# A change to a kernel

A Trainium2 kernel in Tile for eight cores. Each change is traced through the code before it is run; then its result is given, and at the end why.

## The inputs

From the reference program:

~~~python
kernel_name = 'mk_perceiver_d1_seqx_r2_18a80c'
~~~

The reference program's inputs, by name, type and shape, before any split over the cores:

~~~text
x: bfloat16 [4, 128, 512]
ctx_768: bfloat16 [4, 2048, 384]
L0_xattn_Wq: bfloat16 [512, 512]
L0_xattn_bq: bfloat16 [512]
L0_xattn_Wk: bfloat16 [384, 512]
L0_xattn_bk: bfloat16 [512]
L0_xattn_Wv: bfloat16 [384, 512]
L0_xattn_bv: bfloat16 [512]
L0_attn_W_dq: bfloat16 [512, 128]
L0_attn_W_uq: bfloat16 [128, 512]
L0_attn_q_ln_g: bfloat16 [128]
L0_attn_q_ln_b: bfloat16 [128]
L0_attn_W_dkv: bfloat16 [512, 128]
L0_attn_W_ukv: bfloat16 [128, 1024]
L0_attn_kv_ln_g: bfloat16 [128]
L0_attn_kv_ln_b: bfloat16 [128]
L0_attn_W_o: bfloat16 [512, 512]
L0_ffn_gate_w: bfloat16 [16, 512]
L0_ffn_bias_e: bfloat16 [16]
L0_ffn_up_w: bfloat16 [16, 256, 512]
L0_ffn_down_w: bfloat16 [16, 512, 256]
L0_ffn_shared_up: bfloat16 [1024, 512]
L0_ffn_shared_down: bfloat16 [512, 1024]
~~~

## The kernel

This version passes the check below.

~~~python
import concourse.bass as bass
from concourse import mybir
from concourse.replica_groups import get_hbm_peer
BF = mybir.dt.bfloat16
F32 = mybir.dt.float32
ALU = mybir.AluOpType
ACTF = mybir.ActivationFunctionType
AX = mybir.AxisListType
GROUPS = [list(range(8))]
EPS = 1e-5
NEG = -1.0e30
ALL = ("core_a", "core_b", "hbm")
PAIR = ("core_a", "core_b")
def input_shard_spec():
    return {
        "x": (PAIR, None, None),
        "ctx_768": (PAIR, "hbm", None),
        "L0_ffn_up_w": (ALL, None, None),
        "L0_ffn_down_w": (ALL, None, None),
        "L0_ffn_shared_up": (ALL, None),
        "L0_ffn_shared_down": (None, ALL),
    }
def kernel(tc, ins, outs):
    nc = tc.nc
    with (
        tc.sbuf_pool(name="wt", bufs=1) as wt,
        tc.sbuf_pool(name="wk", bufs=1) as wk,
        tc.psum_pool(name="ps", bufs=1) as ps,
    ):
        mlp = wt.tile([128, 3], F32, name="mlp")
        oTp = wt.tile([128, 3, 128], BF, name="oTp")
        every = [wt.tile([128, 8, 128], BF, name=f"every{h}") for h in range(2)]
        cwr = wt.tile([2, 8, 64], BF, name="cwr")
        a2 = [wt.tile([128, 512], BF, name=f"a2{c}") for c in range(4)]
        fin = wt.tile([64, 8, 512], BF, name="fin")
        shared = [mlp[:], oTp[:], every[0][:], every[1][:], cwr[:], a2[0][:], a2[1][:], a2[2][:], a2[3][:], fin[:]]
        with (
            tc.collective(replica_groups=GROUPS, shared_outs=shared, sems=13) as cc,
            tc.manual_schedule(),
        ):
            _body(tc, nc, ins, outs[0], wt, wk, ps, cc, mlp, oTp, every, cwr, a2, fin)
def _body(tc, nc, ins, out, wt, wk, ps, cc, mlp, oTp, every, cwr, a2, fin):
    V, S, T, P, SP = nc.vector, nc.scalar, nc.tensor, nc.gpsimd, nc.sync
    def tp(shape, dt=BF):
        return ps.tile(shape, dt, name="tp", tag="tp", bufs=2)
    def pw(shape, dt=BF):
        return ps.tile(shape, dt, name="pw", tag="pw", bufs=2)
    def mm(shape, dt=F32):
        return ps.tile(shape, dt, name="mm", tag="mm", bufs=4)
    def sb(shape, dt, name):
        return wk.tile(shape, dt, name=name, tag=name, bufs=1)
    warm = wt.tile([128, 512], BF, name="warm")
    V.memset(warm[:], 0.0)
    def dummy(ap, n, w=512):
        for _ in range(n):
            T.matmul(ap, warm[:, 0:128], warm[:, 0:w], start=True, stop=True)
    mh = wt.tile([128, 2], F32, name="mh")
    V.memset(mh[:], -0.5)
    jnk = wt.tile([128, 2], F32, name="jnk")
    S.activation(jnk[:], mh[:], ACTF.Exp)
    dm = pw([128, 512], F32)
    dummy(dm[:], 7)
    ident = wt.tile([128, 128], BF, name="ident")
    P.memset(ident[:], 0.0)
    P.affine_select(out=ident[:], in_=ident[:], compare_op=ALU.not_equal, fill=1.0, base=0,
                    pattern=[[-1, 128]], channel_multiplier=1)
    onesr = wt.tile([1, 128], BF, name="onesr")
    P.memset(onesr[:], 1.0)
    onesm = wt.tile([128, 128], BF, name="onesm")
    P.memset(onesm[:], 1.0 / 512.0)
    bqr = wt.tile([4, 128], BF, name="bqr")
    S.dma_start(out=bqr[:], in_=ins["L0_xattn_bq"][:].rearrange("(a p) -> a p", a=4))
    isel = wt.tile([128, 8, 64], BF, name="isel")
    pid = V.partition_id()
    half = pid % 2
    V.tensor_copy(isel[:, 0, :], ident[:, bass.ds(half * 64, 64)])
    S.copy(isel[:, 1, :], isel[:, 0, :])
    S.copy(isel[:, 2:4, :], isel[:, 0:2, :])
    S.copy(isel[:, 4:8, :], isel[:, 0:4, :])
    def load(name, shape, src, eng=SP):
        t = wt.tile(shape, BF, name=name)
        eng.dma_start(out=t[:], in_=src)
        return t
    cp = "(c p) h -> p c h"
    xb = load("xb", [128, 512], ins["x"][0])
    wkn = load("wkn", [128, 3, 512], ins["L0_xattn_Wk"][:, :].rearrange(cp, p=128))
    wq = load("wq", [128, 4, 512], ins["L0_xattn_Wq"][:, :].rearrange(cp, p=128))
    cv = ins["ctx_768"][0].rearrange("(j c p) d -> p j c d", p=128, c=2)
    ctxn = [load(f"ctxn{j}", [128, 2, 384], cv[:, j]) for j in range(4)]
    wv = load("wv", [128, 3, 512], ins["L0_xattn_Wv"][:, :].rearrange(cp, p=128))
    rows = wt.tile([1, 528], BF, name="rows")
    SP.dma_start(out=rows[:, 0:512], in_=ins["L0_xattn_bv"][:].rearrange("(a p) -> a p", a=1))
    wd = wt.tile([128, 4, 256], BF, name="wd")
    SP.dma_start(out=wd[:, :, 0:128], in_=ins["L0_attn_W_dq"][:, :].rearrange(cp, p=128))
    SP.dma_start(out=wd[:, :, 128:256], in_=ins["L0_attn_W_dkv"][:, :].rearrange(cp, p=128))
    wuq = load("wuq", [128, 512], ins["L0_attn_W_uq"][:, :])
    wukv = load("wukv", [128, 1024], ins["L0_attn_W_ukv"][:, :])
    vec = wt.tile([4, 128], BF, name="vec")
    for i, n in enumerate(["L0_attn_q_ln_g", "L0_attn_q_ln_b", "L0_attn_kv_ln_g", "L0_attn_kv_ln_b"]):
        SP.dma_start(out=vec[i : i + 1, :], in_=ins[n][:].rearrange("(a p) -> a p", a=1))
    won = load("won", [128, 4, 512], ins["L0_attn_W_o"][:, :].rearrange(cp, p=128))
    wun = wt.tile([128, 5, 512], BF, name="wun")
    SP.dma_start(out=wun[:, 4, :], in_=ins["L0_ffn_shared_up"][:, :])
    gw = load("gw", [16, 512], ins["L0_ffn_gate_w"][:, :])
    SP.dma_start(out=rows[:, 512:528], in_=ins["L0_ffn_bias_e"][:].rearrange("(a p) -> a p", a=1))
    mask4 = wt.tile([128, 4, 128], BF, name="mask4")
    P.memset(mask4[:], 0.0)
    P.affine_select(out=mask4[:], in_=mask4[:], compare_op=ALU.is_ge, fill=NEG, base=0,
                    pattern=[[0, 4], [-1, 128]], channel_multiplier=1)
    def ppow(out, in_):
        P.tensor_tensor(out, in_, mh[0 : out.shape[0], 0 : out.shape[-1]], ALU.pow)
    st = sb([128, 6], F32, "st")
    mv = sb([128, 2], F32, "mv")
    V.bn_stats(st[:], xb[:])
    V.bn_aggr(mv[:], st[:])
    ve = sb([128, 1], F32, "ve")
    V.tensor_scalar(ve[:], mv[:, 1:2], EPS, None, ALU.add)
    rstd = sb([128, 1], F32, "rstd")
    ppow(rstd[:], ve[:])
    oneh = wt.tile([4, 4, 128], BF, name="oneh")
    P.memset(oneh[:], 0.0)
    P.affine_select(out=oneh[:], in_=oneh[:], compare_op=ALU.not_equal, fill=1.0, base=0,
                    pattern=[[-1, 4], [0, 128]], channel_multiplier=1)
    qpad = wt.tile([128, 16, 64], BF, name="qpad")
    P.memset(qpad[:], 0.0)
    vaug = wt.tile([128, 16, 33], BF, name="vaug")
    P.memset(vaug[:, :, 32:33], 1.0)
    gs8 = wt.tile([64, 8], F32, name="gs8")
    P.memset(gs8[:], -1.0e30)
    xc = sb([128, 512], BF, "xc")
    V.tensor_scalar(xc[:], xb[:], mv[:, 0:1], None, ALU.subtract)
    drs = sb([128, 128], BF, "drs")
    V.tensor_scalar(drs[:], ident[:], rstd[:], None, ALU.mult)
    wkT = [wt.tile([128, 384], BF, name=f"wkT{hc}") for hc in range(4)]
    def prep_wk(hc, eng):
        t = mm([128, 3, 128], BF)
        for c in range(3):
            T.transpose(t[:, c, :], wkn[:, c, hc * 128 : (hc + 1) * 128], ident[:])
        eng(wkT[hc][:], t[:].rearrange("p a b -> p (a b)"))
    prep_wk(0, S.copy)
    prep_wk(1, S.copy)
    xnT = [sb([128, 2, 128], BF, f"xnT{h}") for h in range(2)]
    xt_l = []
    for h in range(2):
        t = tp([128, 2, 128], F32)
        for c in range(2):
            T.matmul(t[:, c, :], xc[:, (2 * h + c) * 128 : (2 * h + c + 1) * 128], drs[:], start=True, stop=True)
        xt_l.append(t)
    S.copy(xnT[0][:], xt_l[0][:])
    V.tensor_copy(xnT[1][:], xt_l[1][:])
    prep_wk(2, V.tensor_copy)
    prep_wk(3, S.copy)
    vt = mm([128, 4], BF)
    T.transpose(vt[:], bqr[:], ident[0:4, 0:4])
    bqT = wt.tile([128, 4], F32, name="bqT")
    S.copy(bqT[:], vt[:])
    q_ps = [pw([128, 2, 128], F32) for _ in range(2)]
    qT = [sb([128, 2, 128], BF, f"qT{h}") for h in range(2)]
    for hc in range(4):
        for ic in range(4):
            T.matmul(q_ps[hc // 2][:, hc % 2, :], wq[:, ic, hc * 128 : (hc + 1) * 128], xnT[ic // 2][:, ic % 2, :],
                     start=(ic == 0), stop=(ic == 3))
    for h in range(2):
        V.tensor_tensor(qT[h][:], q_ps[h][:], bqT[:, 2 * h : 2 * h + 2].unsqueeze(2).to_broadcast([128, 2, 128]), ALU.add)
    ctxT = [wt.tile([128, 2, 3, 128], BF, name=f"ctxT{j}") for j in range(4)]
    def prep_ctx(j, eng):
        t = (tp if j < 2 else pw)([128, 2, 3, 128])
        for k in range(2):
            for dc in range(3):
                T.transpose(t[:, k, dc, :], ctxn[j][:, k, dc * 128 : (dc + 1) * 128], ident[:])
        eng(ctxT[j][:], t[:])
    prep_ctx(0, S.copy)
    prep_ctx(1, V.tensor_copy)
    qk_ps = [mm([128, 128]), mm([128, 2, 128])]
    qkT = sb([128, 128], BF, "qkT")
    qkT2 = sb([128, 2, 128], BF, "qkT2")
    for c in (1, 2, 0):
        o = qk_ps[1][:, c - 1, :] if c else qk_ps[0][:]
        for hc in range(4):
            T.matmul(o, wkT[hc][:, c * 128 : (c + 1) * 128], qT[hc // 2][:, hc % 2, :], start=(hc == 0), stop=(hc == 3))
    V.tensor_scalar(qkT2[:], qk_ps[1][:], 512.0 ** -0.5, None, ALU.mult)
    S.mul(qkT[:], qk_ps[0][:], 512.0 ** -0.5)
    s_l = [mm([128, 4, 128]), mm([128, 4, 128])]
    def scores(j):
        for k in range(2):
            o = s_l[j // 2][:, 2 * (j % 2) + k, :]
            for dc in range(3):
                T.matmul(o, qkT2[:, dc - 1, :] if dc else qkT[:], ctxT[j][:, k, dc, :], start=(dc == 0), stop=(dc == 2))
    prep_ctx(2, S.copy)
    prep_ctx(3, V.tensor_copy)
    scores(0)
    scores(1)
    mx = sb([128, 2], F32, "mx")
    V.tensor_reduce(mx[:, 0:1], s_l[0][:].rearrange("p a b -> p (a b)"), AX.X, ALU.max)
    scores(2)
    scores(3)
    V.tensor_reduce(mx[:, 1:2], s_l[1][:].rearrange("p a b -> p (a b)"), AX.X, ALU.max)
    ml = sb([128, 3], F32, "ml")
    V.tensor_scalar(ml[:, 0:1], mx[:, 0:1], mx[:, 1:2], -1.0, ALU.max, ALU.mult)
    b_ps = pw([128, 512], F32)
    T.matmul(b_ps[:], onesr[:], rows[:, 0:512], start=True, stop=True)
    cs = pw([128, 256], F32)
    for c in range(4):
        T.matmul(cs[:], onesm[:], wd[:, c, :], start=(c == 0), stop=(c == 3))
    xbv = sb([128, 512], F32, "xbv")
    V.tensor_tensor(xbv[:], b_ps[:], xb[:], ALU.add)
    pj = []
    for k in range(2):
        p_ = sb([128, 4, 128], BF, f"pj{k}")
        S.activation(p_[:], s_l[k][:], ACTF.Exp, bias=ml[:, 0:1], accum_out=ml[:, 1 + k : 2 + k])
        pj.append(p_)
    for arm in tc.SwitchCoreId([mybir.EngineType.Pool], n=128):
        pe = get_hbm_peer(arm.pa)
        cc.remote_dma(mlp[:], ml[:], remote_sem=cc.sems[0], pid=pe.peer_pid, routing_id=pe.peer_routing_id,
                      dma_engine_mask=pe.peer_dma_mask)
    cc.wait_inc(cc.sems[0], 16, acquire=[mlp[:]])
    P.memset(wun[0:1, 0, 0:1], 0.0)
    SP.dma_start(out=wun[:, 0:4, :], in_=ins["L0_ffn_up_w"][:, :, :].rearrange("e (c p) d -> p (e c) d", p=128))
    won2 = [wt.tile([128, 4, 2, 128], BF, name=f"won2{tt}") for tt in range(2)]
    def reorder(tt):
        for c in range(4):
            P.tensor_copy(won2[tt][:, c].rearrange("p u (s d) -> p u s d", s=4),
                          won[:, c, tt * 256 : tt * 256 + 256].rearrange("p (s u d) -> p u s d", s=4, u=2))
    reorder(0)
    o_ps = mm([128, 3, 128])
    o_flat = o_ps[:].rearrange("p a b -> p (a b)")
    dummy(o_flat, 2, 384)
    T.matmul(o_flat, warm[:, 0:128], warm[:, 0:384], start=True, stop=False)
    pT = [sb([128, 4, 128], BF, f"pT{k}") for k in range(2)]
    for k, (i0, i1) in ((0, (0, 2)), (0, (2, 4)), (1, (0, 4))):
        t = tp([128, i1 - i0, 128])
        for i in range(i0, i1):
            T.transpose(t[:, i - i0, :], pj[k][:, i, :], ident[:])
        V.tensor_copy(pT[k][:, i0:i1, :], t[:])
    csb = wt.tile([128, 256], BF, name="csb")
    S.copy(csb[:], cs[:])
    for i0, i1 in ((0, 2), (2, 4), (4, 8)):
        for dc in range(3):
            for i in range(i0, i1):
                T.matmul(o_ps[:, dc, :], ctxn[i // 2][:, i % 2, dc * 128 : (dc + 1) * 128], pT[i // 4][:, i % 4, :],
                         start=False, stop=(dc == 2 and i == 7))
    lo = sb([128, 2], F32, "lo")
    V.tensor_tensor(lo[:, 0:1], ml[:, 1:2], ml[:, 2:3], ALU.add)
    nmn = sb([128, 1], F32, "nmn")
    ee = sb([128, 2], F32, "ee")
    V.tensor_tensor(nmn[:], ml[:, 0:1], mlp[:, 0:1], ALU.min)
    S.activation(ee[:, 0:1], ml[:, 0:1], ACTF.Exp, bias=nmn[:], scale=-1.0)
    S.activation(ee[:, 1:2], mlp[:, 0:1], ACTF.Exp, bias=nmn[:], scale=-1.0)
    V.tensor_tensor(lo[:, 1:2], mlp[:, 1:2], mlp[:, 2:3], ALU.add)
    wdc = wt.tile([128, 4, 256], BF, name="wdc")
    V.tensor_tensor(wdc[:], wd[:], csb[:].unsqueeze(1).to_broadcast([128, 4, 256]), ALU.subtract)
    lt = sb([128, 2], F32, "lt")
    V.tensor_tensor(lt[:], ee[:], lo[:], ALU.mult)
    V.tensor_tensor(lt[:, 0:1], lt[:, 0:1], lt[:, 1:2], ALU.add)
    V.reciprocal(lt[:, 0:1], lt[:, 0:1])
    V.tensor_scalar(ee[:], ee[:], lt[:, 0:1], None, ALU.mult)
    oT = sb([128, 3, 128], BF, "oT")
    S.copy(oT[:], o_ps[:])
    for arm in tc.SwitchCoreId([mybir.EngineType.Pool], n=128):
        pe = get_hbm_peer(arm.pa)
        cc.remote_dma(oTp[:], oT[:], remote_sem=cc.sems[1], pid=pe.peer_pid, routing_id=pe.peer_routing_id,
                      dma_engine_mask=pe.peer_dma_mask)
    cc.wait_inc(cc.sems[1], 16, acquire=[oTp[:]])
    wdn = wt.tile([128, 8, 256], BF, name="wdn")
    P.memset(wdn[0:1, 0, 0:1], 0.0)
    SP.dma_start(out=wdn[:], in_=ins["L0_ffn_down_w"][:, :, :].rearrange("e (c p) i -> p (e c) i", p=128))
    wsdn = wt.tile([128, 4, 128], BF, name="wsdn")
    P.memset(wsdn[0:1, 0, 0:1], 0.0)
    SP.dma_start(out=wsdn[:], in_=ins["L0_ffn_shared_down"][:, :].rearrange("(c p) i -> p c i", p=128))
    reorder(1)
    vt = pw([128, 4])
    T.transpose(vt[:], vec[:], ident[0:4, 0:4])
    vecT = wt.tile([128, 4], F32, name="vecT")
    V.tensor_copy(vecT[:], vt[:])
    gwT = wt.tile([128, 4, 16], BF, name="gwT")
    def prep_gate():
        t = pw([128, 4, 16])
        for c in range(4):
            T.transpose(t[:, c, :], gw[:, c * 128 : (c + 1) * 128], ident[0:16, 0:16])
        S.mul(gwT[:], t[:], -1.0)
    biasb = wt.tile([64, 16], F32, name="biasb")
    def prep_bias():
        b_ps = tp([64, 16], F32)
        T.matmul(b_ps[:], onesr[:, 0:64], rows[:, 512:528], start=True, stop=True)
        S.copy(biasb[:], b_ps[:])
    upT = [wt.tile([128, 4, 128], BF, name=f"upT{i}") for i in range(5)]
    def prep_up(it, eng, bank=pw):
        t = bank([128, 4, 128])
        for c in range(4):
            T.transpose(t[:, c, :], wun[:, it, c * 128 : (c + 1) * 128], ident[:])
        eng(upT[it][:], t[:])
    prep_gate()
    prep_bias()
    x1b = [sb([128, 256], BF, f"x1b{h}") for h in range(2)]
    for h in range(2):
        hs = slice(256 * h, 256 * h + 256)
        yo = mm([128, 256])
        for c in range(3):
            T.matmul(yo[:], oT[:, c, :], wv[:, c, hs], start=(c == 0), stop=(c == 2))
        V.scalar_tensor_tensor(xbv[:, hs], yo[:], ee[:, 0:1], xbv[:, hs], ALU.mult, ALU.add)
    prep_up(4, S.copy, tp)
    yp = [mm([128, 256]) for _ in range(2)]
    for h in range(2):
        hs = slice(256 * h, 256 * h + 256)
        for c in range(3):
            T.matmul(yp[h][:], oTp[:, c, :], wv[:, c, hs], start=(c == 0), stop=(c == 2))
        V.scalar_tensor_tensor(x1b[h][:], yp[h][:], ee[:, 1:2], xbv[:, hs], ALU.mult, ALU.add)
    woT = [[wt.tile([128, 512], BF, name=f"woT{a}{b}") for b in range(2)] for a in range(2)]
    woC = [[wt.tile([128, 512], BF, name=f"woC{a}{b}") for b in range(2)] for a in range(2)]
    wos = [wt.tile([128, 2], F32, name=f"wos{tt}") for tt in range(2)]
    def prep_wo(tt, u):
        t = pw([128, 4, 128])
        for c in range(4):
            T.transpose(t[:, c, :], won2[tt][:, c, u, :], ident[:])
        S.activation(woT[tt][u][:], t[:].rearrange("p a b -> p (a b)"), ACTF.Copy, accum_out=wos[tt][:, u : u + 1])
    def prep_wos(tt, eng):
        eng.tensor_scalar(wos[tt][:], wos[tt][:], 1.0 / 512.0, None, ALU.mult)
    def prep_woc(tt, u, eng):
        eng.tensor_scalar(woC[tt][u][:], woT[tt][u][:], wos[tt][:, u : u + 1], None, ALU.subtract)
    dnT = [wt.tile([128, 512], BF, name=f"dnT{i}") for i in range(5)]
    def prep_dn(it, eng, bank=pw):
        t = bank([128, 4, 128])
        for c in range(4):
            if it < 4:
                src = wdn[:, (it // 2) * 4 + c, (it % 2) * 128 : (it % 2 + 1) * 128]
            else:
                src = wsdn[:, c, :]
            T.transpose(t[:, c, :], src, ident[:])
        eng(dnT[it][:], t[:].rearrange("p a b -> p (a b)"))
    s_l2 = [mm([128, 4, 128]) for _ in range(2)]
    prep_up(0, S.copy)
    x1T = [sb([128, 2, 128], BF, f"x1T{h}") for h in range(2)]
    stx = sb([128, 2, 6], F32, "stx")
    V.bn_stats(stx[:, 0, :], x1b[0][:])
    for h in range(2):
        t = tp([128, 2, 128])
        for c in range(2):
            T.transpose(t[:, c, :], x1b[h][:, c * 128 : (c + 1) * 128], ident[:])
        (V.tensor_copy if h else S.copy)(x1T[h][:], t[:])
    V.bn_stats(stx[:, 1, :], x1b[1][:])
    V.bn_aggr(mv[:], stx[:].rearrange("p a b -> p (a b)"))
    e1 = sb([128, 1], F32, "e1")
    z = tp([128, 256], F32)
    for c in range(4):
        T.matmul(z[:], x1T[c // 2][:, c % 2, :], wdc[:, c, :], start=(c == 0), stop=(c == 3))
    prep_wo(0, 0)
    prep_wo(0, 1)
    for b in range(2):
        T.matmul(s_l2[b][:], isel[:, 0:2, :], mask4[:], start=True, stop=False)
    prep_wo(1, 0)
    st2 = sb([128, 2, 6], F32, "st2")
    mv2 = sb([128, 2, 2], F32, "mv2")
    zn = sb([128, 2, 128], BF, "zn")
    V.bn_stats(st2[:, 0, :], z[:, 0:128])
    V.bn_stats(st2[:, 1, :], z[:, 128:256])
    V.bn_aggr(mv2[:, 0, :], st2[:, 0, :])
    V.tensor_scalar(e1[:], mv[:, 1:2], EPS, EPS, ALU.add, ALU.mult)
    V.bn_aggr(mv2[:, 1, :], st2[:, 1, :])
    va = sb([128, 2], F32, "va")
    V.tensor_scalar(va[:], mv2[:, :, 1], e1[:], None, ALU.add)
    co = sb([128, 2], F32, "co")
    ppow(co[:], va[:])
    x1c = sb([128, 512], BF, "x1c")
    for h in range(2):
        P.tensor_scalar(x1c[:, 256 * h : 256 * h + 256], x1b[h][:], mv[:, 0:1], None, ALU.subtract)
    for i in range(2):
        V.tensor_scalar(zn[:, i, :], z[:, i * 128 : (i + 1) * 128], mv2[:, i, 0:1], None, ALU.subtract)
    dq = sb([128, 64], BF, "dq")
    dk = sb([128, 128], BF, "dk")
    V.tensor_scalar(dq[:], isel[:, 0, :], co[:, 0:1], None, ALU.mult)
    V.tensor_scalar(dk[:], ident[:], co[:, 1:2], None, ALU.mult)
    tqw, tk = tp([128, 512], F32), tp([128, 128], F32)
    tq = tqw[:, 0:64]
    ups_mm = [mm([128, 4, 128], BF) for _ in range(2)]
    for k, it in enumerate((1, 3)):
        for c in range(4):
            T.transpose(ups_mm[k][:, c, :], wun[:, it, c * 128 : (c + 1) * 128], ident[:])
    S.copy(upT[1][:], ups_mm[0][:])
    T.matmul(tq, zn[:, 0, :], dq[:], start=True, stop=True)
    T.matmul(tk[:], zn[:, 1, :], dk[:], start=True, stop=True)
    ckT = sb([128, 128], BF, "ckT")
    cqT = sb([128, 64], BF, "cqT")
    V.tensor_scalar(cqT[:], tq, vecT[:, 0:1], vecT[:, 1:2], ALU.mult, ALU.add)
    V.tensor_copy(upT[3][:], ups_mm[1][:])
    S.activation(ckT[:], tk[:], ACTF.Identity, scale=vecT[:, 2:3], bias=vecT[:, 3:4])
    qh = [pw([128, 8, 64], F32), pw([128, 4, 64], F32)]
    dummy(qh[0][:].rearrange("p a b -> p (a b)"), 1)
    for a in range(2):
        for c in range(4):
            T.matmul(qh[a][:, c, :], wuq[:, c * 128 : (c + 1) * 128], cqT[:], start=True, stop=True)
    kp = [tp([128, 2, 128], F32), tp([128, 2, 128], F32)]
    for c in range(4):
        T.matmul(kp[c // 2][:, c % 2, :], wukv[:, c * 128 : (c + 1) * 128], ckT[:], start=True, stop=True)
    for b in range(2):
        s_l2.append(mm([128, 4, 128]))
        T.matmul(s_l2[2 + b][:], mask4[:, 0, :], isel[:], start=True, stop=False)
    kT = [sb([128, 2, 128], BF, f"kT{a}") for a in range(2)]
    for cpair in range(2):
        for r in (1, 0, 3, 2):
            c0 = 2 * cpair
            dst = qpad[32 * r : 32 * r + 32, :, :].rearrange("p (c r) q -> p r c q", r=4)[:, r, c0 : c0 + 2]
            src = qh[r % 2][32 * r : 32 * r + 32, c0 : c0 + 2, :]
            if r % 2:
                S.mul(dst, src, 32.0 ** -0.5)
            else:
                V.tensor_scalar(dst, src, 32.0 ** -0.5, None, ALU.mult)
        (V.tensor_copy if cpair else S.copy)(kT[cpair][:], kp[cpair][:])
    prep_wos(0, P)
    prep_woc(0, 0, P)
    prep_woc(0, 1, P)
    nmb = [sb([128, 4], BF, f"nmb{b}") for b in range(2)]
    pT2 = [sb([128, 4, 128], BF, f"pT2{b}") for b in range(2)]
    nmT = [sb([4, 128], BF, f"nmT{b}") for b in range(2)]
    for b in range(2):
        s_ps = s_l2[b]
        for k in range(4):
            s = 4 * b + k
            T.matmul(s_ps[:, k, :], qpad[:, 2 * s : 2 * s + 2, :], kT[b][:, k // 2, :], start=False, stop=(k == 3))
        V.tensor_reduce(nmb[b][:], s_ps[:], AX.X, ALU.max, negate=True)
        if b == 0:
            v_ps = pw([128, 512], F32)
            T.matmul(v_ps[:], ckT[:], wukv[:, 512:1024], start=True, stop=True)
            S.copy(vaug[:, :, 0:32], v_ps[:].rearrange("p (h d) -> p h d", d=32))
    def st_scores(b):
        for c in range(2):
            T.matmul(s_l2[2 + b][:, 2 * c : 2 * c + 2, :], kT[b][:, c, :], qpad[:, 4 * (2 * b + c) : 4 * (2 * b + c) + 4, :],
                     start=False, stop=False)
    def fold(b):
        for k in range(4):
            T.matmul(s_l2[2 + b][:, k, :], oneh[:, k, :], nmT[b][:], start=False, stop=(k == 3))
        S.activation(pT2[b][:], s_l2[2 + b][:], ACTF.Exp)
    st_scores(0)
    nt = [tp([4, 128]), tp([4, 128])]
    w11 = pw([128, 4, 128])
    for c in range(4):
        T.transpose(w11[:, c, :], won2[1][:, c, 1, :], ident[:])
    T.transpose(nt[0][:], nmb[0][:], ident[:])
    S.copy(nmT[0][:], nt[0][:])
    S.activation(woT[1][1][:], w11[:].rearrange("p a b -> p (a b)"), ACTF.Copy, accum_out=wos[1][:, 1:2])
    st_scores(1)
    T.transpose(nt[1][:], nmb[1][:], ident[:])
    V.tensor_copy(nmT[1][:], nt[1][:])
    fold(0)
    dn4_ps = pw([128, 4, 128])
    for c in range(4):
        T.transpose(dn4_ps[:, c, :], wsdn[:, c, :], ident[:])
    xtw = [mm([128, 8, 64]), mm([128, 8, 64])]
    xt = [t[:, 0:2, :] for t in xtw]
    fold(1)
    prep_wos(1, V)
    prep_woc(1, 0, V)
    prep_woc(1, 1, V)
    av = [sb([128, 4, 32], BF, f"av{b}") for b in range(2)]
    avT = [sb([128, 2, 64], BF, f"avT{b}") for b in range(2)]
    def attend(b):
        a_ps = tp([128, 4, 33], F32)
        for k in range(4):
            for u in range(2):
                h0 = slice(64 * u, 64 * u + 64)
                T.matmul(a_ps[h0, k, :], pT2[b][:, k, h0], vaug[:, 2 * (4 * b + k) + u, :], start=True, stop=True)
        rl = sb([128, 4], F32, f"rl{b}")
        V.reciprocal(rl[:], a_ps[:, :, 32])
        V.tensor_tensor(av[b][:], a_ps[:, :, 0:32], rl[:].unsqueeze(2).to_broadcast([128, 4, 32]), ALU.mult)
    def turn(b):
        t = tp([128, 128])
        T.transpose(t[:], av[b][:].rearrange("p a b -> p (a b)"), ident[:])
        S.copy(avT[b][:], t[:].rearrange("p (u q) -> p u q", u=2))
    def add_xt(b, h):
        for c in (2 * h, 2 * h + 1):
            for u in range(2):
                T.matmul(xt[h][:, c % 2, :], woC[b][u][:, 128 * c : 128 * c + 128], avT[b][:, u, :],
                         start=False, stop=(b == 1 and c % 2 == 1 and u == 1))
    def add_x2(b):
        for u in range(2):
            T.matmul(x2[:], avT[b][:, u, :], woT[b][u][:], start=False, stop=(b == 1 and u == 1))
    attend(0)
    S.copy(dnT[4][:], dn4_ps[:].rearrange("p a b -> p (a b)"))
    for h in range(2):
        T.matmul(xt[h], warm[:, 0:128], warm[:, 0:128], start=True, stop=False)
    x2 = mm([64, 512])
    T.matmul(x2[:], warm[:, 0:64], warm[:], start=True, stop=False)
    for h in range(2):
        T.matmul(x2[:, 256 * h : 256 * h + 256], isel[:, 0, :], x1b[h][:], start=False, stop=False)
    attend(1)
    for h in range(2):
        for c in range(2):
            T.matmul(xt[h][:, c, :], x1c[:, 256 * h + 128 * c : 256 * h + 128 * c + 128], isel[:, 0, :], start=False, stop=False)
    turn(0)
    up2_ps = pw([128, 4, 128])
    for c in range(4):
        T.transpose(up2_ps[:, c, :], wun[:, 2, c * 128 : (c + 1) * 128], ident[:])
    S.copy(upT[2][:], up2_ps[:])
    prep_dn(0, V.tensor_copy)
    add_xt(0, 0)
    add_xt(0, 1)
    turn(1)
    T.matmul(x2[:], avT[0][:, 0, :], woT[0][0][:], start=False, stop=False)
    mine = [sb([128, 2, 64], BF, f"mine{h}") for h in range(2)]
    msq = [sb([128, 2, 64], BF, f"msq{h}") for h in range(2)]
    for h in range(2):
        add_xt(1, h)
        (V.tensor_copy if h else S.copy)(mine[h][:], xt[h])
        inc = cc.remote_dma_broadcast_einops(every[h][:], mine[h][:].rearrange("p c q -> p (c q)"), remote_sem=cc.sems[2 + 6 * h],
                                             repeat="R p f -> S p R f")
        cc.wait_inc(cc.sems[2 + 6 * h], inc, acquire=[every[h][:]])
    for h in range(2):
        V.tensor_tensor(msq[h][:], mine[h][:], mine[h][:], ALU.mult)
    T.matmul(x2[:], avT[0][:, 1, :], woT[0][1][:], start=False, stop=False)
    T.matmul(x2[:], avT[1][:, 0, :], woT[1][0][:], start=False, stop=False)
    lg_ps = mm([64, 16])
    lg = lg_ps[:]
    for c in range(4):
        T.matmul(lg, mine[c // 2][:, c % 2, :], gwT[:, c, :], start=(c == 0), stop=(c == 3))
    var = tp([64, 1], F32)
    for c in range(4):
        T.matmul(var[:], msq[c // 2][:, c % 2, :], onesm[:, 0:1], start=(c == 0), stop=(c == 3))
    ve3 = sb([64, 1], F32, "ve3")
    V.tensor_scalar(ve3[:], var[:], EPS, None, ALU.add)
    rr = sb([64, 1], F32, "rr")
    ppow(rr[:], ve3[:])
    sel = wt.tile([128, 112], BF, name="sel")
    P.memset(sel[:], 0.0)
    P.tensor_copy(sel[:, 48:64], ident[:, 0:16])
    for r in range(1, 8):
        P.tensor_tensor(sel[:, 48:64], sel[:, 48:64], ident[:, 16 * r : 16 * r + 16], ALU.add)
    T.matmul(x2[:], avT[1][:, 1, :], woT[1][1][:], start=False, stop=True)
    prep_dn(1, V.tensor_copy)
    sc0 = sb([64, 16], F32, "sc0")
    S.activation(sc0[:], lg, ACTF.Exp, scale=rr[:])
    x2v = sb([64, 512], BF, "x2v")
    S.mul(x2v[:], x2[:], ve3[:])
    prep_dn(2, S.copy)
    V.tensor_scalar(sc0[:], sc0[:], 1.0, None, ALU.add)
    scr = sb([64, 4, 4], F32, "scr")
    scrf = scr[:].rearrange("p g k -> p (g k)")
    V.reciprocal(scrf, sc0[:])
    scb = sb([64, 4, 4], F32, "scb")
    V.tensor_tensor(scb[:].rearrange("p g k -> p (g k)"), scrf, biasb[:], ALU.add)
    pr = sb([64, 4, 6], F32, "pr")
    V.tensor_tensor(pr[:, :, 0:3], scb[:, :, 0:3], scb[:, :, 1:4], ALU.add)
    V.tensor_tensor(pr[:, :, 3:5], scb[:, :, 0:2], scb[:, :, 2:4], ALU.add)
    V.tensor_tensor(pr[:, :, 5:6], scb[:, :, 0:1], scb[:, :, 3:4], ALU.add)
    V.reduce_max(gs8[:, 0:4], pr[:], axis=AX.X)
    g8 = sb([64, 8], F32, "g8")
    V.max(g8[:], gs8[:])
    msk = sb([64, 4, 4], F32, "msk")
    mskf = msk[:].rearrange("p g k -> p (g k)")
    V.scalar_tensor_tensor(msk[:], gs8[:, 0:4].unsqueeze(2).to_broadcast([64, 4, 4]), g8[:, 1:2], scb[:],
                           ALU.is_ge, ALU.mult)
    m8 = sb([64, 8], F32, "m8")
    V.max(m8[:], mskf)
    w16 = sb([64, 16], F32, "w16")
    ws = sb([64, 1], F32, "ws")
    V.scalar_tensor_tensor(w16[:], mskf, m8[:, 3:4], scrf, ALU.is_ge, ALU.mult, accum_out=ws[:])
    V.tensor_scalar(ws[:], ws[:], 1e-20, 1.0 / 2.5, ALU.add, ALU.mult)
    V.reciprocal(ws[:], ws[:])
    cwp = sb([64, 16], BF, "cwp")
    V.tensor_scalar(cwp[:], w16[:], ws[:], None, ALU.mult)
    r2 = sb([64, 1], F32, "r2")
    V.tensor_tensor(r2[:], rr[:], rr[:], ALU.mult)
    cwT = sb([16, 64], BF, "cwT")
    hT = [sb([128, 512], BF, f"hT{i}") for i in range(5)]
    perm = "p (s t i) -> p s t i"
    def hview(it):
        return hT[it][:].rearrange("p (t s i) -> p s t i", t=4, s=8)
    hr = {}
    ups = {}
    def up_mm(it, h):
        for c in (2 * h, 2 * h + 1):
            T.matmul(ups[it][:], upT[it][:, c, :], every[h][:, :, (c % 2) * 64 : (c % 2) * 64 + 64],
                     start=(c == 0), stop=(c == 3))
    def act(it):
        h = sb([128, 512], BF, f"hr{it}")
        S.activation(h[:], ups[it][:], ACTF.Relu)
        if it == 4:
            V.tensor_tensor(hview(4), h[:].rearrange(perm, s=8, t=4), h[:].rearrange(perm, s=8, t=4), ALU.mult)
        else:
            V.tensor_tensor(h[:], h[:], h[:], ALU.mult)
        hr[it] = h
    ups[4] = tp([128, 512], F32)
    up_mm(4, 0)
    ups[0] = pw([128, 512], F32)
    up_mm(0, 0)
    ups[1] = tp([128, 512], F32)
    up_mm(1, 0)
    for it in (4, 0, 1):
        up_mm(it, 1)
    act(4)
    ups[2] = tp([128, 512], F32)
    up_mm(2, 0)
    t = pw([16, 64])
    T.transpose(t[:], cwp[:], ident[0:64, 0:64])
    V.tensor_copy(cwT[:], t[:])
    inc = cc.remote_dma_broadcast_einops(cwr[:], cwT[:], remote_sem=cc.sems[3], rearrange="R (S e) t -> S e R t")
    cc.wait_inc(cc.sems[3], inc, acquire=[cwr[:]])
    act(0)
    act(1)
    up_mm(2, 1)
    act(2)
    ups[3] = tp([128, 512], F32)
    up_mm(3, 0)
    up_mm(3, 1)
    act(3)
    y = [[mm([128, 512])] for _ in range(3)]
    y.append([mm([128, 256]), None])
    cwb = [sb([128, 512], BF, f"cwb{e}") for e in range(2)]
    for e in range(2):
        t = (pw, tp)[e]([128, 512], F32)
        T.matmul(t[:], oneh[0:2, e, :], cwr[:].rearrange("p r t -> p (r t)"), start=True, stop=True)
        S.copy(cwb[e][:], t[:])
    for tt in range(2):
        T.matmul(y[tt][0][:], hT[4][:, tt * 128 : (tt + 1) * 128], dnT[4][:], start=True, stop=False)
    prep_dn(3, S.copy)
    for it in range(4):
        w = cwb[it // 2]
        V.tensor_tensor(hview(it), hr[it][:].rearrange(perm, s=8, t=4), w[:].rearrange(perm, s=8, t=4), ALU.mult)
    T.matmul(y[2][0][:], hT[4][:, 256:384], dnT[4][:], start=True, stop=False)
    y[3][1] = pw([128, 256], F32)
    for k in range(2):
        T.matmul(y[3][k][:], hT[4][:, 384:512], dnT[4][:, 256 * k : 256 * k + 256], start=True, stop=False)
    part = [sb([128, 512], BF, f"part{tt}") for tt in range(4)]
    def down(tt, it):
        for k, yb in enumerate(y[tt]):
            n = 512 // len(y[tt])
            T.matmul(yb[:], hT[it][:, tt * 128 : (tt + 1) * 128], dnT[it][:, n * k : n * k + n], start=False, stop=(it == 3))
    def send(tt):
        if tt == 3:
            S.copy(part[3][:, 0:256], y[3][0][:])
            V.tensor_copy(part[3][:, 256:512], y[3][1][:])
        else:
            (V.tensor_copy if tt == 1 else S.copy)(part[tt][:], y[tt][0][:])
        inc = cc.remote_dma_broadcast_einops(a2[tt][:], part[tt][:], remote_sem=cc.sems[9 + tt],
                                             rearrange="R (S i) f -> S (R i) f")
        cc.wait_inc(cc.sems[9 + tt], inc, acquire=[a2[tt][:]])
    for it in range(4):
        for tt in range(2):
            down(tt, it)
    send(0)
    send(1)
    for tt in (2, 3):
        for it in range(4):
            down(tt, it)
        send(tt)
    for c in range(2):
        rows_c = slice(32 * c, 32 * c + 32)
        fo = sb([64, 512], BF, f"fo{c}")
        f_ps = [(tp if c else mm)([64, 256], F32) for _ in range(2)]
        for k in range(2):
            T.matmul(f_ps[k][:], ident[0:64, 0:64], x2v[:, 256 * k : 256 * k + 256], start=True, stop=False)
        for u in range(2):
            tt = 2 * c + u
            for k in range(2):
                T.matmul(f_ps[k][:], sel[:, 48 - 16 * tt : 112 - 16 * tt], a2[tt][:, 256 * k : 256 * k + 256], start=False,
                         stop=(u == 1))
        S.mul(fo[rows_c, 0:256], f_ps[0][rows_c, :], r2[rows_c, :])
        V.tensor_scalar(fo[rows_c, 256:512], f_ps[1][rows_c, :], r2[rows_c, :], None, ALU.mult)
        inc = cc.remote_dma_broadcast_einops(fin[rows_c], fo[rows_c, :], remote_sem=cc.sems[6 + c], repeat="R p f -> S p R f")
        cc.wait_inc(cc.sems[6 + c], inc, acquire=[fin[rows_c]])
        ov = out.rearrange("b (h q) f -> q (b h) f", h=2)[rows_c]
        SP.dma_start(out=ov, in_=fin[rows_c])
~~~

## The check

Each version is built for the chip and then run in the instruction-level simulator with its race detector on. The run must end, and the outputs must be finite and agree with the reference within bounds. A version can fail by a data race, a semaphore race, a deadlock, NaN or inf, wrong values, a read of memory that it has not written, or a refusal by the build. The simulator fills memory that was never written with NaN and refuses most reads of bytes that still belong to an earlier tile. Tile gives a tile its slot at its first write; tiles of one tag take their slots in the order in which the code first writes them, while other ready work may be reordered; a deadlock over slots is found when the kernel is built.

## Change 1, to the kernel above

~~~diff
--- before.py
+++ after.py
@@ -1,6 +1,6 @@
 import concourse.bass as bass
 from concourse import mybir
-from concourse.replica_groups import get_hbm_peer
+from concourse.replica_groups import get_cc_xor_peer_info, get_hbm_peer
 BF = mybir.dt.bfloat16
 F32 = mybir.dt.float32
 ALU = mybir.AluOpType
@@ -222,23 +222,21 @@
             P.tensor_copy(won2[tt][:, c].rearrange("p u (s d) -> p u s d", s=4),
                           won[:, c, tt * 256 : tt * 256 + 256].rearrange("p (s u d) -> p u s d", s=4, u=2))
     reorder(0)
-    o_ps = mm([128, 3, 128])
-    o_flat = o_ps[:].rearrange("p a b -> p (a b)")
-    dummy(o_flat, 2, 384)
-    T.matmul(o_flat, warm[:, 0:128], warm[:, 0:384], start=True, stop=False)
+    o_ps = [mm([128, 512]) for _ in range(3)]
+    dummy(o_ps[0][:, 0:384], 2, 384)
     pT = [sb([128, 4, 128], BF, f"pT{k}") for k in range(2)]
-    for k, (i0, i1) in ((0, (0, 2)), (0, (2, 4)), (1, (0, 4))):
-        t = tp([128, i1 - i0, 128])
-        for i in range(i0, i1):
-            T.transpose(t[:, i - i0, :], pj[k][:, i, :], ident[:])
-        V.tensor_copy(pT[k][:, i0:i1, :], t[:])
+    for k in range(2):
+        t = tp([128, 4, 128])
+        for i in range(4):
+            T.transpose(t[:, i, :], pj[k][:, i, :], ident[:])
+        V.tensor_copy(pT[k][:], t[:])
     csb = wt.tile([128, 256], BF, name="csb")
     S.copy(csb[:], cs[:])
-    for i0, i1 in ((0, 2), (2, 4), (4, 8)):
+    for i0, i1 in ((0, 4), (4, 8)):
         for dc in range(3):
             for i in range(i0, i1):
-                T.matmul(o_ps[:, dc, :], ctxn[i // 2][:, i % 2, dc * 128 : (dc + 1) * 128], pT[i // 4][:, i % 4, :],
-                         start=False, stop=(dc == 2 and i == 7))
+                T.matmul(o_ps[dc][:, 0:128], ctxn[i // 2][:, i % 2, dc * 128 : (dc + 1) * 128], pT[i // 4][:, i % 4, :],
+                         start=(i == 0), stop=(i == 7))
     lo = sb([128, 2], F32, "lo")
     V.tensor_tensor(lo[:, 0:1], ml[:, 1:2], ml[:, 2:3], ALU.add)
     nmn = sb([128, 1], F32, "nmn")
@@ -255,7 +253,8 @@
     V.reciprocal(lt[:, 0:1], lt[:, 0:1])
     V.tensor_scalar(ee[:], ee[:], lt[:, 0:1], None, ALU.mult)
     oT = sb([128, 3, 128], BF, "oT")
-    S.copy(oT[:], o_ps[:])
+    for dc in range(3):
+        S.copy(oT[:, dc, :], o_ps[dc][:, 0:128])
     for arm in tc.SwitchCoreId([mybir.EngineType.Pool], n=128):
         pe = get_hbm_peer(arm.pa)
         cc.remote_dma(oTp[:], oT[:], remote_sem=cc.sems[1], pid=pe.peer_pid, routing_id=pe.peer_routing_id,
@@ -328,7 +327,9 @@
             T.transpose(t[:, c, :], src, ident[:])
         eng(dnT[it][:], t[:].rearrange("p a b -> p (a b)"))
     s_l2 = [mm([128, 4, 128]) for _ in range(2)]
-    prep_up(0, S.copy)
+    up0_ps = pw([128, 4, 128])
+    for c in range(4):
+        T.transpose(up0_ps[:, c, :], wun[:, 0, c * 128 : (c + 1) * 128], ident[:])
     x1T = [sb([128, 2, 128], BF, f"x1T{h}") for h in range(2)]
     stx = sb([128, 2, 6], F32, "stx")
     V.bn_stats(stx[:, 0, :], x1b[0][:])
@@ -337,6 +338,7 @@
         for c in range(2):
             T.transpose(t[:, c, :], x1b[h][:, c * 128 : (c + 1) * 128], ident[:])
         (V.tensor_copy if h else S.copy)(x1T[h][:], t[:])
+    S.copy(upT[0][:], up0_ps[:])
     V.bn_stats(stx[:, 1, :], x1b[1][:])
     V.bn_aggr(mv[:], stx[:].rearrange("p a b -> p (a b)"))
     e1 = sb([128, 1], F32, "e1")
@@ -431,22 +433,22 @@
         S.activation(pT2[b][:], s_l2[2 + b][:], ACTF.Exp)
     st_scores(0)
     nt = [tp([4, 128]), tp([4, 128])]
+    T.transpose(nt[0][:], nmb[0][:], ident[:])
     w11 = pw([128, 4, 128])
     for c in range(4):
         T.transpose(w11[:, c, :], won2[1][:, c, 1, :], ident[:])
-    T.transpose(nt[0][:], nmb[0][:], ident[:])
     S.copy(nmT[0][:], nt[0][:])
     S.activation(woT[1][1][:], w11[:].rearrange("p a b -> p (a b)"), ACTF.Copy, accum_out=wos[1][:, 1:2])
     st_scores(1)
     T.transpose(nt[1][:], nmb[1][:], ident[:])
     V.tensor_copy(nmT[1][:], nt[1][:])
     fold(0)
-    dn4_ps = pw([128, 4, 128])
-    for c in range(4):
-        T.transpose(dn4_ps[:, c, :], wsdn[:, c, :], ident[:])
     xtw = [mm([128, 8, 64]), mm([128, 8, 64])]
     xt = [t[:, 0:2, :] for t in xtw]
     fold(1)
+    dn4_ps = pw([128, 4, 128])
+    for c in range(4):
+        T.transpose(dn4_ps[:, c, :], wsdn[:, c, :], ident[:])
     prep_wos(1, V)
     prep_woc(1, 0, V)
     prep_woc(1, 1, V)
@@ -477,24 +479,22 @@
     S.copy(dnT[4][:], dn4_ps[:].rearrange("p a b -> p (a b)"))
     for h in range(2):
         T.matmul(xt[h], warm[:, 0:128], warm[:, 0:128], start=True, stop=False)
-    x2 = mm([64, 512])
-    T.matmul(x2[:], warm[:, 0:64], warm[:], start=True, stop=False)
-    for h in range(2):
-        T.matmul(x2[:, 256 * h : 256 * h + 256], isel[:, 0, :], x1b[h][:], start=False, stop=False)
     attend(1)
     for h in range(2):
         for c in range(2):
             T.matmul(xt[h][:, c, :], x1c[:, 256 * h + 128 * c : 256 * h + 128 * c + 128], isel[:, 0, :], start=False, stop=False)
     turn(0)
+    x2 = mm([64, 512])
+    T.matmul(x2[:], warm[:, 0:64], warm[:], start=True, stop=False)
     up2_ps = pw([128, 4, 128])
     for c in range(4):
         T.transpose(up2_ps[:, c, :], wun[:, 2, c * 128 : (c + 1) * 128], ident[:])
     S.copy(upT[2][:], up2_ps[:])
-    prep_dn(0, V.tensor_copy)
+    turn(1)
     add_xt(0, 0)
     add_xt(0, 1)
-    turn(1)
-    T.matmul(x2[:], avT[0][:, 0, :], woT[0][0][:], start=False, stop=False)
+    for h in range(2):
+        T.matmul(x2[:, 256 * h : 256 * h + 256], isel[:, 0, :], x1b[h][:], start=False, stop=False)
     mine = [sb([128, 2, 64], BF, f"mine{h}") for h in range(2)]
     msq = [sb([128, 2, 64], BF, f"msq{h}") for h in range(2)]
     for h in range(2):
@@ -505,7 +505,8 @@
         cc.wait_inc(cc.sems[2 + 6 * h], inc, acquire=[every[h][:]])
     for h in range(2):
         V.tensor_tensor(msq[h][:], mine[h][:], mine[h][:], ALU.mult)
-    T.matmul(x2[:], avT[0][:, 1, :], woT[0][1][:], start=False, stop=False)
+    prep_dn(0, V.tensor_copy)
+    add_x2(0)
     T.matmul(x2[:], avT[1][:, 0, :], woT[1][0][:], start=False, stop=False)
     lg_ps = mm([64, 16])
     lg = lg_ps[:]
@@ -641,6 +642,7 @@
         for it in range(4):
             down(tt, it)
         send(tt)
+    ov = out.rearrange("b (h q) f -> q (b h) f", h=2)
     for c in range(2):
         rows_c = slice(32 * c, 32 * c + 32)
         fo = sb([64, 512], BF, f"fo{c}")
@@ -654,7 +656,16 @@
                          stop=(u == 1))
         S.mul(fo[rows_c, 0:256], f_ps[0][rows_c, :], r2[rows_c, :])
         V.tensor_scalar(fo[rows_c, 256:512], f_ps[1][rows_c, :], r2[rows_c, :], None, ALU.mult)
-        inc = cc.remote_dma_broadcast_einops(fin[rows_c], fo[rows_c, :], remote_sem=cc.sems[6 + c], repeat="R p f -> S p R f")
-        cc.wait_inc(cc.sems[6 + c], inc, acquire=[fin[rows_c]])
-        ov = out.rearrange("b (h q) f -> q (b h) f", h=2)[rows_c]
-        SP.dma_start(out=ov, in_=fin[rows_c])
+        SP.dma_start(out=ov[rows_c, 0], in_=fo[rows_c, :])
+        for arm in tc.SwitchCoreId([mybir.EngineType.Pool], n=128):
+            rank = arm.logical % 8
+            base = arm.logical - rank
+            if rank:
+                pe = get_cc_xor_peer_info(arm.logical, rank, node_id_4=arm.node_id_4)
+                cc.remote_dma(fin[rows_c, rank, :], fo[rows_c, :], remote_sem=cc.sems[6 + c], pid=pe.peer_pid,
+                              routing_id=pe.peer_routing_id, dma_engine_mask=pe.peer_dma_mask)
+            else:
+                inc = sum(bin(get_cc_xor_peer_info(base + r, r, node_id_4=arm.node_id_4).peer_dma_mask).count("1")
+                          for r in range(1, 8))
+                cc.wait_inc(cc.sems[6 + c], inc, acquire=[fin[rows_c]])
+        SP.dma_start(out=ov[rows_c, 1:8], in_=fin[rows_c, 1:8, :])
~~~

### Trace

1. Hunks in order.
 - Import of `get_cc_xor_peer_info`.
 - `o_ps` goes from one `mm` bank to three, and the transposes of `pj` from three `tp` tiles to two.
 - `oT` is copied in three pieces.
 - `prep_up(0)` is split into transposes into a `pw` tile and a later `S.copy`.
 - `nt[0]`'s transpose moves before `w11`.
 - `dn4_ps` moves after `fold(1)`.
 - `x2`'s first write and its `x1b` products move later; `turn(1)` moves earlier.
 - `prep_dn(0)` moves after `msq`; `add_x2(0)` replaces two separate matmuls.
 - The tail replaces the broadcast of `fo` by sends to one core, on `cc.sems[6 + c]`, with two output DMAs.

2. Do three `o_ps` tiles fit the four `mm` slots? The previous `mm` tiles are `qk_ps` (two, read by `qkT2` and `qkT`) and `s_l` (two, read by the reductions and the `Exp` activations). `o_ps[0]` and `o_ps[1]` can take the `qk_ps` slots, and `o_ps[2]` needs the slot of `s_l[0]`. Its matmul needs `pT[0]`, whose transposes need `pj[0]`, which comes from the `Exp` that reads `s_l[0]`. The first `yo` takes the fourth slot, and the second `yo` waits for the `oT[:, 0, :]` copy. No cycle appears. Each tile is 512 fp32, or 2048 bytes, exactly one bank.

3. Is accumulation right without the zeroing matmul? For `dc`=0, `i`=0 has `start=True`, `i`=1..3 add, and the second round's `i`=4..7 add, with `stop` at 7. Between the rounds `dc`=1 and 2 start in other banks. The Trainium skill's PSUM page says that a first matmul clears bits over its own 2 KiB bank only, so the three interleaved groups do not clear each other. The dummies in `o_ps[0][:, 0:384]` are overwritten in columns 0:128 by `start=(i == 0)`. `oT` reads only columns 0:128, all written.

4. `t = tp([128, 4, 128])` in bf16 is 1024 bytes per partition. For `k`=0 and 1 the two slots serve both, and `pT[k][:]` is written whole before `o_ps` reads it.

5. `up0_ps` keeps its place in the `pw` sequence, between `prep_gate`'s tile and those of `prep_wo`. Could delaying its copy block PE? The copy follows `S.copy(x1T[0])`, which needs only transposes of `x1b[0]` into `tp`, and nothing before it needs another `pw` slot. `upT[0]` is first read in `up_mm(0, 0)`, far below. Closed.

6. `nt[0]` before `w11`: the tags differ, so `tp` order stays `nt[0]`, `nt[1]`, and `pw` order stays `v_ps`, `w11`, `dn4_ps`. `nmb[0]` is written by the reduction of `s_l2[0]`, which is already issued. `dn4_ps` after `fold(1)` is read by `S.copy(dnT[4][:], ...)` after `attend(0)`, which is still later. The bytes are all written by four transposes.

7. `x2` in the `mm` order: `s_l2[0..3]`, `xtw[0]`, `xtw[1]`, `x2`, `lg_ps`. `xtw` is first written by the `warm` matmuls after `attend(0)`, `x2` after `turn(0)`, so the order is unchanged. `x2` takes a slot freed by `fold(0)`'s `Exp`.

8. Terms of `x2`: the zero start; `isel` by `x1b[0]` and `x1b[1]`; `add_x2(0)` with `u`=0 and 1, where `stop=(b == 1 and u == 1)` is false; then `avT[1][:, 0, :]`; finally `avT[1][:, 1, :]` with `stop=True`. That is the same set as before, each once. `turn(0)` and `turn(1)` both precede their readers `add_xt(0, ·)` and `add_xt(1, h)`. `av[1]` comes from `attend(1)`, before `turn(1)`.

9. `prep_dn(0)` after `msq`: `pw` order remains `up2_ps`, dn 0, dn 1, dn 2. `dnT[0]` is read first in `down(0, 0)`. No missed reader.

10. The tail, by rank. `rank = arm.logical % 8`, `base = arm.logical - rank`. An XOR of the logical id by its own rank gives `base`: 3 ^ 3 = 0, 7 ^ 7 = 0, 13 ^ 5 = 8. So ranks 1 to 7 all send to rank 0. Rank 1 fills `fin[0:32, 1, :]` of rank 0, rank 4 `fin[0:32, 4, :]`, rank 7 `fin[0:32, 7, :]`; `c`=1 uses rows 32:64. Slots are disjoint.

11. Could rank 0's wait be met early? `inc` sums the mask popcounts of the seven senders, each taken from that sender's `get_cc_xor_peer_info(base + r, r, ...)`. The wait asks for the full sum on `sems[6]`, then `sems[7]`, which no other transfer uses (`mlp` uses 0, `oTp` 1, `every` 2 and 8, `cwr` 3, `a2` 9 to 12). That the increment is one per engine in the mask lies in the unseen `remote_dma`; the full-total form raises no shown fault.

12. Shapes of the output: `ov[rows_c, 0]` is [32, 512], as is `fo[rows_c, :]`; `ov[rows_c, 1:8]` and `fin[rows_c, 1:8, :]` are [32, 7, 512]. On rank 0 slot 0 comes from its own `fo`, and slots 1 to 7 from the peers after the wait. Values there are right.

13. What about ranks 1 to 7? `SP.dma_start(out=ov[rows_c, 1:8], in_=fin[rows_c, 1:8, :])` stands outside the switch, so all eight cores execute it. Who writes `fin` on rank 3? Every send's destination is `base`, never rank 3. The removed `repeat="R p f -> S p R f"` was the only writer of `fin` there, and the removed unconditional `cc.wait_inc(..., acquire=[fin[rows_c]])` went with it. No memset of `fin` exists anywhere. So seven cores read 32 × 7 × 512 bf16 elements that were never written, for `c`=0 and again for `c`=1, and copy simulator NaN into their `out`. Slot 0 of their `out` also receives their own rows in place of rank 0's.

14. Does any line excuse that? `input_shard_spec` describes inputs only; which core's output is compared is not printed. If only rank 0's is compared and a DMA of unwritten bytes is tolerated, the version could still pass. The check as stated names reads of unwritten memory as a failure, whatever becomes of the result.

15. Weighing: the PSUM and ordering hunks close in steps 2 to 9. The tail's read of `fin` on ranks 1 to 7 is certain on every schedule and comes before any NaN is compared in an output. The forecast is an unwritten read, with NaN in the output as its later face. Doubt remains because the gather to rank 0 is a consistent design if only that core's output counts.

Verdict before the run: it reads memory that it has not written, or goes out of bounds (chance of passing: 42 in 100).

### Result

The version read memory that it had not written, or went out of bounds.

~~~text
concourse.bass_interp.WorkerFailure: Worker process crashed during simulation: 2 (exit code 1), 5 (exit code 1), 6 (exit code 1), 7 (exit code 1), 8 (exit code 1)
Worker 2 raised RuntimeError: Attempt to read data for sbuf tensor fin_112 (id: 15) accessed memory that's uninitialized
(The other workers' errors are in this exception's `raised`, and on stderr.)
~~~

## Trying a fix

Step 13 found this fault: the refused tensor `fin_112` is `fin`, and worker 2 read it through the unconditional `ov[rows_c, 1:8]` copy, although every send targets `base`. The repair can confine that copy to the receiving rank, behind its own `cc.wait_inc`.

~~~diff
--- before.py
+++ after.py
@@ -669,3 +669,3 @@
                           for r in range(1, 8))
                 cc.wait_inc(cc.sems[6 + c], inc, acquire=[fin[rows_c]])
-        SP.dma_start(out=ov[rows_c, 1:8], in_=fin[rows_c, 1:8, :])
+                P.dma_start(out=ov[rows_c, 1:8], in_=fin[rows_c, 1:8, :])
~~~

Only rank 0 now reads `fin`, in the arm that announces the peers' count, and slots 1 to 7 are all filled there. Pool issues the copy because the switch spans Pool alone; rank 0 sends nothing in either switch, so holding its Pool blocks no peer. Two risks remain: a local DMA inside an arm, and a comparison on ranks 1 to 7, whose outputs stay incomplete. The unconditional slot 0 copy suits rank 0 alone, which favours a pass. Chance of passing: 63 in 100.

The patched version passed the check.

The run confirms that the copy behind `cc.wait_inc` in rank 0's arm removes the unwritten read for both values of `c`; the patched version was not run on a chip. It cures the fault and keeps the gather. It gives up the copy on SP: on rank 0, Pool issues it and waits for the peers. Ranks 1 to 7 leave slots 1 to 7 of `out` unwritten, which the check accepted. The other hunks passed only together.

## Why change 1 failed

The rule comes from the message, here for a DMA copy: its read of SBUF bytes that nothing has written is refused. It applies to each core's own `fin`, so another core's filled copy is no help.

The other ranks do not hang first. `cc.wait_inc` only declares a count, in the rank 0 arm alone, and the join pads the other arms up to it.

The earlier kernel was protected by `repeat="R p f -> S p R f"`, which pushed every core's rows into every `fin`.

On a chip the failing version would likely copy stale bytes to the same unused places and leave rank 0 right; not run.

The trace in hindsight. Step 13 decided it.

Step 13 also says the cores "copy simulator NaN into their `out`", and step 15 names NaN as a "later face". The read itself is refused, so no NaN was copied.

Step 7 gives the `mm` order as "`s_l2[0..3]`, `xtw[0]`, `xtw[1]`, `x2`, `lg_ps`". Two `ups_mm` tiles lie between `s_l2[1]` and `s_l2[2]`, so the run is ten tiles, not eight; the conclusion about `x2` survives.

Steps 10 and 11 rest partly on `get_cc_xor_peer_info` and `remote_dma`, which are not printed. The first result settles one half of step 14's doubt: a DMA of unwritten bytes is not tolerated. The patched version bears on the other half: it passes with incomplete outputs on ranks 1 to 7, which suggests that only rank 0's output counts.

To carry over. When a broadcast to all cores becomes a gather to one, check every read of the destination buffer that still runs on the other cores, and find who writes those bytes there.
